# First version of a fused graph-aggregation and top-2 mixture-of-experts kernel with hand-placed semaphores

A Trainium2 kernel in raw Bass, reviewed for correctness before it was run.

## The reference

~~~python
import numpy as np
import jax
import jax.numpy as jnp
def _softmax(x, axis=-1):
    return jax.nn.softmax(x, axis=axis)
def _gelu(x):
    return jax.nn.gelu(x, approximate=True)
def _silu(x):
    return jax.nn.silu(x)
def _sigmoid(x):
    return jax.nn.sigmoid(x)
def _layernorm(x, axis=-1, eps=1e-05):
    m = jnp.mean(x, axis=axis, keepdims=True)
    v = jnp.var(x, axis=axis, keepdims=True)
    return (x - m) / jnp.sqrt(v + eps)
def _scatter_add(tgt, idx, src, axis=0):
    return tgt.at[idx].add(src)
def _segment_sum(src, seg, n):
    return jax.ops.segment_sum(src, seg, n)
kernel_name = 'mk_adj_ffn_d1_adj_r2_0ff995'
def setup_inputs(seed: int=0):
    np.random.seed(seed)
    _w = jnp.asarray
    def _rec_inputs():
        import jax
        import jax.numpy as jnp
        _gk = jax.random.key(seed)
        x = -0.0002928 + 1 * jax.random.normal(jax.random.fold_in(_gk, 1), (4096, 128), jnp.float32)
        _w = (1.0 + jnp.arange(4096, dtype=jnp.float32)) ** (-0.5)
        _w = _w / _w.mean()
        _pij = jnp.clip(0.00390625 * _w[:, None] * _w[None, :], 0.0, 1.0)
        _a = jax.random.uniform(jax.random.fold_in(_gk, 2), (4096, 4096)) < _pij
        _a = jnp.logical_or(_a, jnp.eye(4096, dtype=bool))
        _af = _a.astype(jnp.float32)
        _af = _af * jax.random.uniform(jax.random.fold_in(_gk, 3), (4096, 4096), jnp.float32, 0.05, 6.10351e-05)
        adj = _af
        return (x, adj)
    x, adj = _rec_inputs()
    def _L0_gnn_setup():
        import jax, jax.numpy as jnp
        import numpy as np
        N_NODES = 8192
        D_FEAT = 128
        key = jax.random.key(seed)
        k1, k2, k3 = jax.random.split(key, 3)
        x = jax.random.normal(k1, (N_NODES, D_FEAT), dtype=jnp.float32)
        adj_matrix = jax.random.uniform(k2, (N_NODES, N_NODES), dtype=jnp.float32) / N_NODES
        W = jax.random.normal(k3, (D_FEAT, D_FEAT), dtype=jnp.float32) / np.sqrt(D_FEAT)
        b = jnp.zeros((D_FEAT,), dtype=jnp.float32)
        return {'x': x, 'adj_matrix': adj_matrix, 'W': W, 'b': b}
    _L0_gnn_all = _L0_gnn_setup()
    _L0_gnn_in = {k: v for k, v in _L0_gnn_all.items() if k in ('W', 'b')}
    del _L0_gnn_all
    def _L0_ffn_setup():
        import jax, jax.numpy as jnp
        import numpy as np
        D_IN, D_HID, D_OUT = (128, 256, 128)
        N_EXPERTS, TOP_K = (64, 2)
        B, S = (8, 2048)
        key = jax.random.key(seed)
        ks = jax.random.split(key, 8)
        scale_in = 1.0 / np.sqrt(D_IN)
        scale_hid = 1.0 / np.sqrt(D_HID)
        return {'x': jax.random.normal(ks[0], (B, S, D_IN), dtype=jnp.float32), 'Wr': jax.random.uniform(ks[1], (D_IN, N_EXPERTS), jnp.float32, -scale_in, scale_in), 'br': jax.random.uniform(ks[2], (N_EXPERTS,), jnp.float32, -scale_in, scale_in), 'W1': jax.random.uniform(ks[3], (N_EXPERTS, D_IN, D_HID), jnp.float32, -scale_in, scale_in), 'b1': jax.random.uniform(ks[4], (N_EXPERTS, D_HID), jnp.float32, -scale_in, scale_in), 'W2': jax.random.uniform(ks[5], (N_EXPERTS, D_HID, D_OUT), jnp.float32, -scale_hid, scale_hid), 'b2': jax.random.uniform(ks[6], (N_EXPERTS, D_OUT), jnp.float32, -scale_hid, scale_hid)}
    _L0_ffn_all = _L0_ffn_setup()
    _L0_ffn_in = {k: v for k, v in _L0_ffn_all.items() if k in ('Wr', 'br', 'W1', 'b1', 'W2', 'b2')}
    del _L0_ffn_all
    return {'x': x, 'adj': adj, 'L0_gnn_W': _L0_gnn_in['W'], 'L0_gnn_b': _L0_gnn_in['b'], 'L0_ffn_Wr': _L0_ffn_in['Wr'], 'L0_ffn_br': _L0_ffn_in['br'], 'L0_ffn_W1': _L0_ffn_in['W1'], 'L0_ffn_b1': _L0_ffn_in['b1'], 'L0_ffn_W2': _L0_ffn_in['W2'], 'L0_ffn_b2': _L0_ffn_in['b2']}
def reference(x, adj, L0_gnn_W, L0_gnn_b, L0_ffn_Wr, L0_ffn_br, L0_ffn_W1, L0_ffn_b1, L0_ffn_W2, L0_ffn_b2):
    import jax
    import jax.numpy as jnp
    def _L0_gnn_ref(x, adj_matrix, W, b):
        import jax, jax.numpy as jnp
        import numpy as np
        N_NODES = 8192
        D_FEAT = 128
        h = jnp.einsum('nd,ed->ne', x, W) + b
        return jnp.matmul(adj_matrix, h)
    def _L0_ffn_ref(x, Wr, br, W1, b1, W2, b2):
        import jax, jax.numpy as jnp
        import numpy as np
        D_IN, D_HID, D_OUT = (128, 256, 128)
        N_EXPERTS, TOP_K = (64, 2)
        B, S = (8, 2048)
        Bx, Sx, D = x.shape
        xf = x.reshape(-1, D)
        T = xf.shape[0]
        E = Wr.shape[1]
        logits = xf @ Wr + br
        topk_logits, topk_idx = jax.lax.top_k(logits, TOP_K)
        gates = jax.nn.softmax(topk_logits, axis=1)
        combine = jnp.zeros((T, E), xf.dtype).at[jnp.arange(T)[:, None], topk_idx].add(gates)
        out = jnp.zeros((T, W2.shape[-1]), xf.dtype)
        for e in range(E):
            h = jax.nn.relu(xf @ W1[e] + b1[e])
            y = h @ W2[e] + b2[e]
            out = out + combine[:, e:e + 1] * y
        return out.reshape(Bx, Sx, -1)
    x = x + _L0_gnn_ref(_layernorm(x, axis=-1), adj, L0_gnn_W, L0_gnn_b)
    x = x + _L0_ffn_ref(_layernorm(x, axis=-1)[None], L0_ffn_Wr, L0_ffn_br, L0_ffn_W1, L0_ffn_b1, L0_ffn_W2, L0_ffn_b2)[0]
    return x
_drawn_inputs = setup_inputs
def setup_inputs(seed=0):
    import zlib
    import numpy as np
    out = dict(_drawn_inputs(seed))
    spreads = {'L0_gnn_b': (0.0, 0.1)}
    factors = {'L0_ffn_b1': 3.983}
    for name, (base, spread) in spreads.items():
        noise = np.random.default_rng([zlib.crc32(name.encode()), seed]).standard_normal(out[name].shape)
        drawn = base * np.exp(spread * noise) if base else spread * noise
        out[name] = jnp.asarray(drawn.astype(out[name].dtype))
    for name, factor in factors.items():
        out[name] = (out[name] * factor).astype(out[name].dtype)
    return out
~~~

## The kernel

A first version; none has passed the check yet.

The kernel computes the whole block in one launch: layernorm and linear layer, dense adjacency product with residual, a second layernorm, top-2 routing over 64 experts, and the expert FFNs with their gated sum. Node features stay in SBUF while the adjacency streams through eight slots, and each chunk is routed in the gaps between the next chunk's matmuls. Rows are scattered in DRAM into 128-row blocks that each belong to one expert. The block loop then loads only the weights its block needs and scatters the results back per (choice, token) pair. The five engines run separate programs tied by counting semaphores, with the first-phase statistics, transposes and projections pipelined in groups of eight tiles.

~~~python
import concourse.bass as bass
from concourse import mybir
from contextlib import ExitStack
P = 128
N = 4096
D = 128
HID = 256
E = 64
K = 2
EPS = 1e-5
R_STEPS = 36
TILES = N // P
TPC = 4
CHUNK = TPC * P
CHUNKS = N // CHUNK
SLOTS = 8
CPS = TILES // SLOTS
GROUP = 8
BLOCKS = (N * K + E * (P - 1)) // P + 1
TURN = 8
PAIR = 2
ROWS = BLOCKS * P
RW = D + 2
WCOLS = HID + HID // P * D + HID // P
C_ID, C_TRI, C_IOTA, C_DEST, C_BLK = 0, P, 2 * P, 2 * P + E, 2 * P + E + K * TILES
C_COLS = C_BLK + 1
TURNS = BLOCKS // TURN
assert BLOCKS == 128 and BLOCKS % TURN == 0
def gnn_moe(nc, x, adj_t, w_t, b, w_router, b_router, w_experts, b2, consts, out):
    F32, BF16 = mybir.dt.float32, mybir.dt.bfloat16
    I32, U32 = mybir.dt.int32, mybir.dt.uint32
    ALU, ACT, AX = mybir.AluOpType, mybir.ActivationFunctionType, mybir.AxisListType
    rows_dram = nc.dram_tensor("dispatched_rows", [ROWS, RW], F32)
    pair_out = nc.dram_tensor("pair_out", [K * N, D], F32)
    with ExitStack() as ctx:
        def sb(name, shape, dt=F32):
            return ctx.enter_context(nc.sbuf_tensor(name, shape, dt))
        def ps(name, shape=(P, 512)):
            return ctx.enter_context(nc.psum_tensor(name, list(shape), F32))
        def sem(name):
            return ctx.enter_context(nc.semaphore(name))
        cst = sb("cst", [P, C_COLS])
        ident = cst[:, C_ID:C_ID + P]
        iota_e = cst[:, C_IOTA:C_IOTA + E]
        block_start = cst[:, C_BLK:C_BLK + 1]
        tri = sb("tri", [P, P], BF16)
        ones = sb("ones", [P, P], BF16)
        eps = sb("eps", [P, 1])
        spare = sb("spare", [1, 1])
        wt = sb("wt", [P, D])
        b_bc = sb("b_bc", [P, D])
        wr = sb("wr", [P, E])
        br_bc = sb("br_bc", [P, E])
        b2_sb = sb("b2_sb", [2 * E, D])
        zeros = sb("zeros", [P, 16 * RW])
        x_sb = sb("x_sb", [P, TILES, D])
        h_sb = sb("h_sb", [P, TILES, D])
        adj_sb = sb("adj_sb", [P, SLOTS, CPS, CHUNK])
        xn_t = sb("xn_t", [P, 2, P])
        h_stats = sb("h_stats", [P, TILES, 6])
        h_mv = sb("h_mv", [P, TILES, 2])
        h_rstd = sb("h_rstd", [P, TILES])
        h_sd = sb("h_sd", [P, TILES])
        agg_t = sb("agg_t", [P, CHUNK])
        stats = sb("stats", [P, TPC, 6])
        mv = sb("mv", [P, TPC, 2])
        sd = sb("sd", [P, TPC])
        rstd = sb("rstd", [P, TPC])
        xln = sb("xln", [P, TPC, D])
        xln_t = sb("xln_t", [P, CHUNK])
        logits = sb("logits", [P, TPC, E])
        top = sb("top", [P, TPC, 8])
        top_at = sb("top_at", [P, TPC, 8], U32)
        top_f = sb("top_f", [P, K, TPC])
        gap = sb("gap", [P, TPC])
        ex = sb("ex", [P, TPC])
        exp1 = sb("exp1", [P, TPC])
        gates = sb("gates", [P, K, TPC])
        onehot = sb("onehot", [P, K, TPC, E])
        chosen = sb("chosen", [P, TPC, E], BF16)
        weighted = sb("weighted", [P, K, TPC, E])
        combine = sb("combine", [P, TPC, E])
        combine_t = sb("combine_t", [P, CHUNK // 2])
        rank = sb("rank", [P, TPC, E])
        slot_a = sb("slot_a", [P, TPC, E])
        slot_b = sb("slot_b", [P, TPC, E])
        slot_k = sb("slot_k", [P, K, TPC])
        slot_of = sb("slot_of", [P, CHUNKS, K, TPC], U32)
        count = sb("count", [P, E])
        count_n = sb("count_n", [P, E])
        room = sb("room", [P, E])
        room_n = sb("room_n", [P, E])
        room_i = sb("room_i", [P, 2, E], I32)
        added = sb("added", [P, E])
        ends = sb("ends", [P, E])
        given = sb("given", [P, 1])
        shift = sb("shift", [P, E])
        shift_n = sb("shift_n", [P, E])
        shift_d = sb("shift_d", [P, E])
        opened = sb("opened", [P, E])
        zero_e = sb("zero_e", [P, E])
        le = sb("le", [P, E])
        le_n = sb("le_n", [P, 1])
        le_m = sb("le_m", [P, 1])
        expert_of = sb("expert_of", [P, 1])
        expert_row = sb("expert_row", [1, BLOCKS], I32)
        rows_sb = sb("rows_sb", [P, CHUNKS, K, TPC, RW])
        xb = sb("xb", [P, TURN // PAIR, PAIR, RW])
        wb = sb("wb", [P, TURN, WCOLS])
        xb_t = sb("xb_t", [P, 2, P])
        hid_t = sb("hid_t", [P, 2, HID // P, P])
        y_sb = sb("y_sb", [P, TURN, D])
        y_to = sb("y_to", [P, TURN], U32)
        pairs_sb = adj_sb[:, :, :, :].rearrange("p s c n -> p (s c n)")[:, 0:K * TILES * D].rearrange(
            "p (k t d) -> p k t d", k=K, d=D)
        acc = [ps(f"acc{i}") for i in range(2)]
        bank = [ps(f"bank{i}") for i in range(6)]
        agg_ps, xlnt_ps, logit_ps, rank_ps, combt_ps, bias_ps = bank
        consts_in, x_in = sem("consts_in"), [sem(f"x_in{g}") for g in range(TILES // GROUP)]
        small_ready = sem("small_ready")
        adj_in = [sem(f"adj_in{s}") for s in range(SLOTS)]
        adj_used = sem("adj_used")
        zeros_set, rows_zeroed = sem("zeros_set"), sem("rows_zeroed")
        h_step, h_var, h_sqrt, xn_ready = sem("h_step"), sem("h_var"), sem("h_sqrt"), sem("xn_ready")
        xnt_done, xnt_copied, h_done, h_ready = sem("xnt_done"), sem("xnt_copied"), sem("h_done"), sem("h_ready")
        agg_copied, agg_back = sem("agg_copied"), sem("agg_back")
        r_step, var_ready, sd_ready = sem("r_step"), sem("var_ready"), sem("sd_ready")
        xln_ready, xlnt_done, xlnt_copied = sem("xln_ready"), sem("xlnt_done"), sem("xlnt_copied")
        logits_done, gap_ready, ex_ready = sem("logits_done"), sem("gap_ready"), sem("ex_ready")
        chosen_ready, rank_done, combine_ready = sem("chosen_ready"), sem("rank_done"), sem("combine_ready")
        combt_done, combt_copied, bias_done = sem("combt_done"), sem("combt_copied"), sem("bias_done")
        bias_added, rows_copied, slots_ready, gates_set = (
            sem("bias_added"), sem("rows_copied"), sem("slots_ready"), sem("gates_set"))
        dispatched = sem("dispatched")
        experts_turned, experts_known = sem("experts_turned"), sem("experts_known")
        xb_in = [sem(f"xb_in{s}") for s in range(TURN // PAIR)]
        xb_free = sem("xb_free")
        wb_in = [sem(f"wb_in{s}") for s in range(TURN)]
        xbt_done, xbt_copied, hid_done, hid_ready = sem("xbt_done"), sem("xbt_copied"), sem("hid_done"), sem("hid_ready")
        y_done, y_ready = sem("y_done"), sem("y_ready")
        y_out = [sem(f"y_out{s}") for s in range(TURN)]
        pairs_in = [sem(f"pairs_in{i}") for i in range(CHUNKS)]
        f_step, out_ready, stored = sem("f_step"), sem("out_ready"), sem("stored")
        block = ctx.enter_context(nc.Block())
        @block.sync
        def _(sp):
            xv = x.rearrange("(t p) d -> p t d", p=P)
            sp.dma_start(cst[:, :], consts).then_inc(consts_in, 16)
            for g in range(TILES // GROUP):
                sp.dma_start(x_sb[:, g * GROUP:(g + 1) * GROUP, :], xv[:, g * GROUP:(g + 1) * GROUP, :]).then_inc(x_in[g], 16)
                if g == 0:
                    sp.dma_start(wt[:, :], w_t).then_inc(consts_in, 16)
                    sp.dma_start(b_bc[:, :], b.rearrange("(o d) -> o d", o=1).to_broadcast([P, D])).then_inc(consts_in, 16)
            for s in range(SLOTS):
                sp.dma_start(adj_sb[:, s, :, :], adj_t[0, :, s * CPS:(s + 1) * CPS, :]).then_inc(adj_in[s], 16)
            sp.dma_start(wr[:, :], w_router).then_inc(consts_in, 16)
            sp.dma_start(br_bc[:, :], b_router.rearrange("(o d) -> o d", o=1).to_broadcast([P, E])).then_inc(consts_in, 16)
            for half in range(2):
                sp.dma_start(b2_sb[half * E:(half + 1) * E, :], b2).then_inc(consts_in, 16)
            rows_z = rows_dram.ap().rearrange("(z p r) c -> z p (r c)", p=P, r=16)
            def load_chunk(j, zero_part):
                for s in range(SLOTS):
                    sp.wait_ge(adj_used, (j - 1) * SLOTS + s + 1)
                    sp.dma_start(adj_sb[:, s, :, :], adj_t[bass.ds(j, 1), :, s * CPS:(s + 1) * CPS, :].rearrange(
                        "o p c n -> p (o c) n")).then_inc(adj_in[s], 16)
                    if zero_part is not None and s % 2 == 1 and s < 7:
                        z = zero_part * 3 + s // 2
                        if z < rows_z.shape[0]:
                            if z == 0:
                                sp.wait_ge(zeros_set, 1)
                            sp.dma_start(rows_z[z], zeros[:, :]).then_inc(rows_zeroed, 16)
            for j in range(1, 4):
                load_chunk(j, j - 1)
            with sp.Fori(4, CHUNKS) as j:
                load_chunk(j, None)
            sp.wait_ge(dispatched, 16 * CHUNKS * K * TPC)
            sp.wait_ge(experts_known, 1)
            rows_v = rows_dram.ap().rearrange("(l u p) c -> l p u c", u=PAIR, p=P)
            def load_turn(i):
                for m in range(TURN):
                    n = TURN * i + m
                    first = isinstance(i, int)
                    if m % PAIR == 0:
                        if not first:
                            sp.wait_ge(xb_free, (TURN // PAIR) * (i - 1) + m // PAIR + 1)
                        sp.dma_start(xb[:, m // PAIR, :, :], rows_v[bass.ds((TURN // PAIR) * i + m // PAIR, 1), :, :, :].rearrange(
                            "o p u c -> p (o u) c")).then_inc(xb_in[m // PAIR], 16)
                    e = sp.value_load(expert_row[0:1, bass.ds(n, 1)], min_val=0, max_val=E - 1)
                    if not first:
                        sp.wait_ge(y_done, n - TURN + 1)
                    sp.dma_start(wb[:, m, :], w_experts[bass.ds(e, 1), :, :].rearrange("o p c -> p (o c)")).then_inc(wb_in[m], 16)
            load_turn(0)
            with sp.Fori(1, TURNS) as i:
                load_turn(i)
            for m in range(TURN):
                sp.wait_ge(y_out[m], 16 * TURNS)
            pv = pair_out.ap().rearrange("(k t p) d -> p k t d", k=K, p=P)
            for c in range(CHUNKS):
                ts = slice(c * TPC, (c + 1) * TPC)
                for k in range(K):
                    sp.dma_start(pairs_sb[:, k, ts, :], pv[:, k, ts, :]).then_inc(pairs_in[c], 16)
            ov = out.rearrange("(t p) d -> p t d", p=P)
            for c in range(CHUNKS):
                ts = slice(c * TPC, (c + 1) * TPC)
                sp.wait_ge(out_ready, c + 1)
                sp.dma_start(ov[:, ts, :], x_sb[:, ts, :]).then_inc(stored, 16)
            sp.wait_ge(stored, 16 * CHUNKS)
        @block.gpsimd
        def _(pool):
            pool.memset(zeros[:, :], 0.0).then_inc(zeros_set, 1)
            pool.wait_ge(rows_zeroed, 16 * 8)
            for j in range(CHUNKS):
                pool.wait_ge(slots_ready, j + 1)
                pool.wait_ge(gates_set, j + 1)
                pool.wait_ge(rows_copied, j + 1)
                for k in range(K):
                    for q in range(TPC):
                        pool.indirect_dma_start(
                            out=rows_dram[:, :], out_offset=bass.IndirectOffsetOnAxis(ap=slot_of[:, j, k, q:q + 1], axis=0),
                            in_=rows_sb[:, j, k, q, :], in_offset=None, bounds_check=ROWS - 1,
                            oob_is_err=False).then_inc(dispatched, 16)
            last_pair = pool.to_reg(K * N - 1)
            with pool.Fori(0, TURNS) as i:
                for m in range(TURN):
                    pool.wait_ge(y_ready, TURN * i + m + 1)
                    pool.indirect_dma_start(
                        out=pair_out[:, :], out_offset=bass.IndirectOffsetOnAxis(ap=y_to[:, m:m + 1], axis=0),
                        in_=y_sb[:, m, :], in_offset=None, bounds_check=last_pair,
                        oob_is_err=False).then_inc(y_out[m], 16)
        @block.scalar
        def _(act):
            act.wait_ge(small_ready, 1)
            for c in range(TILES):
                if c % GROUP == 0:
                    g = c // GROUP
                    gs = slice(g * GROUP, (g + 1) * GROUP)
                    act.wait_ge(h_var, g + 1)
                    act.activation(h_sd[:, gs], h_mv[:, gs, 1], ACT.Sqrt, bias=eps[:, 0:1]).then_inc(h_sqrt, 1)
                act.wait_ge(xnt_done, c + 1)
                if c >= 2:
                    act.wait_ge(h_done, c - 1)
                act.copy(xn_t[:, c % 2, :], bank[c % 2][:, 0:P]).then_inc(xnt_copied, 1)
            def chunk(j, par):
                act.wait_ge(adj_used, SLOTS * (j + 1))
                act.copy(agg_t[:, :], acc[par][:, :]).then_inc(agg_copied, 1)
                act.wait_ge(var_ready, j + 1)
                act.activation(sd[:, :], mv[:, :, 1], ACT.Sqrt, bias=eps[:, 0:1]).then_inc(sd_ready, 1)
                act.wait_ge(xlnt_done, j + 1)
                act.copy(xln_t[:, :], xlnt_ps[:, :]).then_inc(xlnt_copied, 1)
                act.copy(rows_sb[:, bass.ds(j, 1), 0, :, 0:D], xln[:, :, :].rearrange("p (o q) d -> p o q d", o=1))
                act.copy(rows_sb[:, bass.ds(j, 1), 1, :, 0:D], xln[:, :, :].rearrange("p (o q) d -> p o q d", o=1)).then_inc(rows_copied, 1)
                act.wait_ge(gap_ready, j + 1)
                act.activation(ex[:, :], gap[:, :], ACT.Exp).then_inc(ex_ready, 1)
                act.wait_ge(combt_done, j + 1)
                act.copy(combine_t[:, :], combt_ps[:, 0:CHUNK // 2]).then_inc(combt_copied, 1)
            with act.Fori(0, CHUNKS // 2) as jj:
                for par in range(2):
                    chunk(2 * jj + par, par)
            def relu_turn(i):
                for m in range(TURN):
                    n = TURN * i + m
                    act.wait_ge(wb_in[m], 16 * (i + 1))
                    act.wait_ge(hid_done, n + 1)
                    if not isinstance(n, int) or n >= 2:
                        act.wait_ge(y_done, n - 1)
                    for f in range(HID // P):
                        last = act.activation(hid_t[:, m % 2, f, :], bank[2 + m % 2][:, f * P:(f + 1) * P], ACT.Relu,
                                              bias=wb[:, m, WCOLS - HID // P + f:WCOLS - HID // P + f + 1])
                    last.then_inc(hid_ready, 1)
            relu_turn(0)
            with act.Fori(1, TURNS) as i:
                relu_turn(i)
        @block.vector
        def _(dve):
            dve.wait_ge(consts_in, 16)
            dve.tensor_copy(tri[:, :], cst[:, C_TRI:C_TRI + P])
            dve.memset(ones[:, :], 1.0)
            dve.memset(eps[:, :], EPS).then_inc(small_ready, 1)
            for t in (count, room, shift, zero_e, expert_of, given):
                last = dve.memset(t[:, :], 0.0)
            for j in range(CHUNKS):
                last = dve.tensor_copy(rows_sb[:, j, :, :, D + 1], cst[:, C_DEST:C_DEST + K * TILES].rearrange(
                    "p (k j q) -> p k j q", k=K, q=TPC)[:, :, j, :])
            last.then_inc(small_ready, 1)
            steps = [0]
            def step(ins):
                steps[0] += 1
                ins.then_inc(h_step, 1)
            def settled():
                dve.wait_ge(h_step, steps[0])
            def h_tile_stats(c):
                step(dve.bn_stats(h_stats[:, c, :], x_sb[:, c, :]))
            def h_finish(c):
                dve.wait_ge(h_done, c + 1)
                dve.tensor_tensor(h_sb[:, c, :], bank[4 + c % 2][:, 0:D], b_bc[:, :], ALU.add).then_inc(h_ready, 1)
            for g in range(TILES // GROUP):
                dve.wait_ge(x_in[g], 16)
                if g == 1:
                    dve.wait_ge(consts_in, 48)
                for i in range(GROUP):
                    h_tile_stats(g * GROUP + i)
                    if g:
                        h_finish((g - 1) * GROUP + i)
                settled()
                for i in range(GROUP):
                    last = dve.bn_aggr(h_mv[:, g * GROUP + i, :], h_stats[:, g * GROUP + i, :])
                last.then_inc(h_var, 1)
                dve.wait_ge(h_sqrt, g + 1)
                gs = slice(g * GROUP, (g + 1) * GROUP)
                step(dve.reciprocal(h_rstd[:, gs], h_sd[:, gs]))
                settled()
                for i in range(GROUP):
                    c = g * GROUP + i
                    dve.tensor_scalar(h_sb[:, c, :], x_sb[:, c, :], h_mv[:, c, 0:1], h_rstd[:, c:c + 1],
                                      ALU.subtract, ALU.mult).then_inc(xn_ready, 1)
            for c in range(TILES - GROUP, TILES):
                h_finish(c)
            dve.wait_ge(consts_in, 7 * 16)
            with dve.Fori(0, CHUNKS) as j:
                done = [0]
                def rstep(ins):
                    done[0] += 1
                    ins.then_inc(r_step, 1)
                def rsettled():
                    dve.wait_ge(r_step, R_STEPS * j + done[0])
                def bc(t):
                    return t[:, :].rearrange("p (o e) -> p o e", o=1).to_broadcast([P, TPC, E])
                def carry_wait():
                    dve.tensor_copy(spare[0:1, 0:1], cst[0:1, 0:1])
                x1 = x_sb[:, bass.ds(TPC * j, TPC), :]
                dve.wait_ge(agg_back, j + 1)
                rstep(dve.tensor_tensor(x1, agg_ps[:, :].rearrange("p (q d) -> p q d", d=D), x1, ALU.add))
                rsettled()
                carry_wait()
                for q in range(TPC):
                    last = dve.bn_stats(stats[:, q, :], x_sb[:, bass.ds(TPC * j + q, 1), :])
                rstep(last)
                rsettled()
                carry_wait()
                for q in range(TPC):
                    last = dve.bn_aggr(mv[:, q, :], stats[:, q, :])
                last.then_inc(var_ready, 1)
                dve.wait_ge(sd_ready, j + 1)
                rstep(dve.reciprocal(rstd[:, :], sd[:, :]))
                rsettled()
                dve.wait_ge(rows_copied, j)
                for q in range(TPC):
                    last = dve.tensor_scalar(xln[:, q:q + 1, :], x_sb[:, bass.ds(TPC * j + q, 1), :], mv[:, q, 0:1],
                                             rstd[:, q:q + 1], ALU.subtract, ALU.mult)
                last.then_inc(xln_ready, 1)
                dve.wait_ge(logits_done, j + 1)
                rstep(dve.tensor_tensor(logits[:, :, :], logit_ps[:, 0:TPC * E].rearrange("p (q e) -> p q e", e=E),
                                        bc(br_bc), ALU.add))
                rsettled()
                carry_wait()
                for q in range(TPC):
                    last = dve.max(top[:, q, :], logits[:, q, :])
                rstep(last)
                rsettled()
                carry_wait()
                for q in range(TPC):
                    last = dve.max_index(top_at[:, q, :], top[:, q, :], logits[:, q, :])
                rstep(last)
                dve.tensor_tensor(gap[:, :], top[:, :, 1], top[:, :, 0], ALU.subtract).then_inc(gap_ready, 1)
                rsettled()
                rstep(dve.tensor_copy(top_f[:, :, :], top_at[:, :, 0:K].rearrange("p q k -> p k q")))
                rsettled()
                for k in range(K):
                    last = dve.tensor_tensor(
                        onehot[:, k, :, :], bc(iota_e),
                        top_f[:, k, :].rearrange("p (q o) -> p q o", o=1).to_broadcast([P, TPC, E]), ALU.is_equal)
                rstep(last)
                rsettled()
                dve.tensor_tensor(chosen[:, :, :], onehot[:, 0, :, :], onehot[:, 1, :, :], ALU.add).then_inc(chosen_ready, 1)
                dve.wait_ge(ex_ready, j + 1)
                rstep(dve.tensor_scalar_add(exp1[:, :], ex[:, :], 1.0))
                rsettled()
                rstep(dve.reciprocal(gates[:, 0, :], exp1[:, :]))
                rsettled()
                rstep(dve.tensor_tensor(gates[:, 1, :], ex[:, :], gates[:, 0, :], ALU.mult))
                rsettled()
                dve.tensor_copy(rows_sb[:, bass.ds(j, 1), :, :, D], gates[:, :, :].rearrange(
                    "p (o k) q -> p o k q", o=1)).then_inc(gates_set, 1)
                for k in range(K):
                    last = dve.tensor_tensor(
                        weighted[:, k, :, :], onehot[:, k, :, :],
                        gates[:, k, :].rearrange("p (q o) -> p q o", o=1).to_broadcast([P, TPC, E]), ALU.mult)
                rstep(last)
                rsettled()
                dve.tensor_tensor(combine[:, :, :], weighted[:, 0, :, :], weighted[:, 1, :, :], ALU.add).then_inc(combine_ready, 1)
                dve.wait_ge(rank_done, j + 1)
                rstep(dve.tensor_tensor(rank[:, :, :], rank_ps[:, 0:TPC * E].rearrange("p (q e) -> p q e", e=E), bc(count), ALU.add))
                rstep(dve.tensor_tensor(count_n[:, :], rank_ps[:, TPC * E:(TPC + 1) * E], count[:, :], ALU.add))
                rsettled()
                rstep(dve.tensor_copy(count[:, :], count_n[:, :]))
                rstep(dve.tensor_scalar_add(room_i[:, 0, :], count_n[:, :], float(P - 1)))
                rsettled()
                rstep(dve.tensor_scalar(room_i[:, 1, :], room_i[:, 0, :], -P, None, ALU.bitwise_and))
                rsettled()
                rstep(dve.tensor_copy(room_n[:, :], room_i[:, 1, :]))
                rstep(dve.tensor_tensor(slot_a[:, :, :], rank[:, :, :], bc(room), ALU.is_ge))
                rsettled()
                rstep(dve.tensor_tensor(added[:, :], room_n[:, :], room[:, :], ALU.subtract))
                rsettled()
                rstep(dve.tensor_tensor_scan(ends[:, :], added[:, :], zero_e[:, :], given[:, 0:1], ALU.add, ALU.add))
                rsettled()
                rstep(dve.tensor_tensor(shift_n[:, :], ends[:, :], room_n[:, :], ALU.subtract))
                rstep(dve.tensor_copy(given[:, :], ends[:, E - 1:E]))
                rstep(dve.tensor_copy(room[:, :], room_n[:, :]))
                rsettled()
                rstep(dve.tensor_tensor(shift_d[:, :], shift_n[:, :], shift[:, :], ALU.subtract))
                rsettled()
                rstep(dve.tensor_tensor(slot_b[:, :, :], slot_a[:, :, :], bc(shift_d), ALU.mult))
                rstep(dve.tensor_tensor(slot_a[:, :, :], rank[:, :, :], bc(shift), ALU.add))
                rsettled()
                rstep(dve.tensor_tensor(rank[:, :, :], slot_a[:, :, :], slot_b[:, :, :], ALU.add))
                rsettled()
                for k in range(K):
                    last = dve.tensor_tensor(weighted[:, k, :, :], onehot[:, k, :, :], rank[:, :, :], ALU.mult)
                rstep(last)
                rsettled()
                rstep(dve.reduce_sum(slot_k[:, :, :], weighted[:, :, :, :], axis=AX.X))
                rsettled()
                dve.tensor_copy(slot_of[:, bass.ds(j, 1), :, :], slot_k[:, :, :].rearrange(
                    "p (o k) q -> p o k q", o=1)).then_inc(slots_ready, 1)
                rstep(dve.scalar_tensor_tensor(opened[:, :], added[:, :], 0.0, shift_d[:, :], ALU.is_gt, ALU.mult))
                rsettled()
                rstep(dve.tensor_tensor(shift_n[:, :], opened[:, :], shift[:, :], ALU.add))
                rsettled()
                rstep(dve.tensor_copy(shift[:, :], shift_n[:, :]))
                rstep(dve.tensor_scalar(le[:, :], ends[:, :], block_start, 0.0, ALU.is_le, ALU.add, accum_out=le_n[:, :]))
                rsettled()
                rstep(dve.scalar_tensor_tensor(le_m[:, :], le_n[:, :], float(E), le_n[:, :], ALU.is_lt, ALU.mult))
                rsettled()
                rstep(dve.tensor_tensor(expert_of[:, :], expert_of[:, :], le_m[:, :], ALU.add))
                dve.wait_ge(bias_done, j + 1)
                dve.tensor_tensor(x1, bias_ps[:, :].rearrange("p (q d) -> p q d", d=D), x1, ALU.add).then_inc(bias_added, 1)
                rsettled()
                assert done[0] == R_STEPS, done[0]
            dve.wait_ge(r_step, R_STEPS * CHUNKS)
            dve.wait_ge(experts_turned, 1)
            dve.tensor_copy(expert_row[0:1, :], logit_ps[0:1, 0:BLOCKS]).then_inc(experts_known, 1)
            def copy_t(n, m):
                dve.wait_ge(xbt_done, n + 1)
                if not isinstance(n, int) or n >= 2:
                    dve.wait_ge(hid_done, n - 1)
                dve.tensor_copy(xb_t[:, m % 2, :], bank[m % 2][:, 0:P]).then_inc(xbt_copied, 1)
            def scale_turn(i, first, last):
                for m in range(TURN):
                    n = TURN * i + m
                    if not last or m + 2 < TURN:
                        copy_t(n + 2, m)
                    if m % PAIR == 0:
                        dve.wait_ge(xb_in[m // PAIR], 16 * (i + 1))
                        if not first:
                            for u in range(PAIR):
                                dve.wait_ge(y_out[m + u], 16 * i)
                        dve.tensor_scalar(y_to[:, m:m + PAIR], xb[:, m // PAIR, :, D + 1], -1.0, float(K * N), ALU.mult, ALU.add)
                    dve.wait_ge(y_done, n + 1)
                    dve.tensor_scalar(y_sb[:, m, :], bank[4 + m % 2][:, 0:D], xb[:, m // PAIR, m % PAIR, D:D + 1], None,
                                      ALU.mult).then_inc(y_ready, 1)
                    if m % PAIR == PAIR - 1:
                        dve.engine_nop().then_inc(xb_free, 1)
            copy_t(0, 0)
            copy_t(1, 1)
            scale_turn(0, True, False)
            with dve.Fori(1, TURNS - 1) as i:
                scale_turn(i, False, False)
            scale_turn(TURNS - 1, False, True)
            for c in range(CHUNKS):
                ts = slice(c * TPC, (c + 1) * TPC)
                dve.wait_ge(pairs_in[c], 16 * K)
                dve.tensor_tensor(x_sb[:, ts, :], x_sb[:, ts, :], pairs_sb[:, 0, ts, :], ALU.add).then_inc(f_step, 1)
                dve.wait_ge(f_step, c + 1)
                dve.tensor_tensor(x_sb[:, ts, :], x_sb[:, ts, :], pairs_sb[:, 1, ts, :], ALU.add).then_inc(out_ready, 1)
        @block.tensor
        def _(pe):
            def accumulate(s, bank_acc):
                for i in range(CPS):
                    c = s * CPS + i
                    last = pe.matmul(bank_acc[:, :], h_sb[:, c, :], adj_sb[:, s, i, :], start=(c == 0), stop=(c == TILES - 1))
                last.then_inc(adj_used, 1)
            pe.wait_ge(consts_in, 16)
            for c in range(TILES + 3):
                if c < TILES:
                    pe.wait_ge(xn_ready, c + 1)
                    pe.transpose(bank[c % 2][:, 0:P], h_sb[:, c, :], ident).then_inc(xnt_done, 1)
                if c == 0:
                    pe.wait_ge(consts_in, 48)
                if 1 <= c <= TILES:
                    t = c - 1
                    pe.wait_ge(xnt_copied, t + 1)
                    if t >= 2:
                        pe.wait_ge(h_ready, t - 1)
                    pe.matmul(bank[4 + t % 2][:, 0:D], xn_t[:, t % 2, :], wt[:, :], start=True, stop=True).then_inc(h_done, 1)
                if c >= 3:
                    t = c - 3
                    pe.wait_ge(h_ready, t + 1)
                    if t % CPS == 0:
                        pe.wait_ge(adj_in[t // CPS], 16)
                    last = pe.matmul(acc[0][:, :], h_sb[:, t, :], adj_sb[:, t // CPS, t % CPS, :], start=(t == 0), stop=(t == TILES - 1))
                    if t % CPS == CPS - 1:
                        last.then_inc(adj_used, 1)
            def back(j):
                pe.wait_ge(agg_copied, j + 1)
                for q in range(TPC):
                    last = pe.transpose(agg_ps[:, q * P:(q + 1) * P], agg_t[:, q * P:(q + 1) * P], ident)
                last.then_inc(agg_back, 1)
            def turn_rows(j):
                pe.wait_ge(xln_ready, j + 1)
                for q in range(TPC):
                    last = pe.transpose(xlnt_ps[:, q * P:(q + 1) * P], xln[:, q, :], ident)
                last.then_inc(xlnt_done, 1)
            def route(j):
                pe.wait_ge(xlnt_copied, j + 1)
                for q in range(TPC):
                    last = pe.matmul(logit_ps[:, q * E:(q + 1) * E], xln_t[:, q * P:(q + 1) * P], wr[:, :], start=True, stop=True)
                last.then_inc(logits_done, 1)
            def count_ranks(j):
                pe.wait_ge(chosen_ready, j + 1)
                for q in range(TPC + 1):
                    for r in range(min(q + 1, TPC)):
                        last = pe.matmul(rank_ps[:, q * E:(q + 1) * E], (tri if r == q else ones)[:, :], chosen[:, r, :],
                                         start=(r == 0), stop=(r == min(q, TPC - 1)))
                last.then_inc(rank_done, 1)
            def turn_combine(j):
                pe.wait_ge(combine_ready, j + 1)
                for h in range(TPC // 2):
                    last = pe.transpose(combt_ps[:, h * P:(h + 1) * P], combine[:, 2 * h:2 * h + 2, :].rearrange(
                        "p q e -> p (q e)"), ident)
                last.then_inc(combt_done, 1)
            def second_bias(j):
                pe.wait_ge(combt_copied, j + 1)
                for q in range(TPC):
                    last = pe.matmul(bias_ps[:, q * D:(q + 1) * D], combine_t[q % 2 * E:(q % 2 + 1) * E, q // 2 * P:(q // 2 + 1) * P],
                                     b2_sb[q % 2 * E:(q % 2 + 1) * E, :], start=True, stop=True)
                last.then_inc(bias_done, 1)
            pieces = {0: back, 2: turn_rows, 3: route, 5: count_ranks, 6: turn_combine, 7: second_bias}
            def chunk(j, par):
                for s in range(SLOTS):
                    pe.wait_ge(adj_in[s], 16 * (j + 1))
                    accumulate(s, acc[par])
                    if s in pieces:
                        pieces[s](j - 1)
            pe.wait_ge(consts_in, 7 * 16)
            pe.wait_ge(small_ready, 2)
            with pe.Fori(0, (CHUNKS - 2) // 2) as jj:
                chunk(2 * jj + 1, 1)
                chunk(2 * jj + 2, 0)
            chunk(CHUNKS - 1, 1)
            for s in sorted(pieces):
                pieces[s](CHUNKS - 1)
            pe.wait_ge(r_step, R_STEPS * CHUNKS)
            pe.matmul(logit_ps[0:1, 0:BLOCKS], expert_of[:, 0:1], ident, start=True, stop=True).then_inc(experts_turned, 1)
            def turn_block(i, m):
                n = TURN * i + m
                if m % PAIR == 0:
                    pe.wait_ge(xb_in[m // PAIR], 16 * (i + 1))
                pe.transpose(bank[m % 2][:, 0:P], xb[:, m // PAIR, m % PAIR, 0:D], ident).then_inc(xbt_done, 1)
            def first_layer(i, m):
                n = TURN * i + m
                pe.wait_ge(wb_in[m], 16 * (i + 1))
                pe.wait_ge(xbt_copied, n + 1)
                for f in range(HID // P):
                    last = pe.matmul(bank[2 + m % 2][:, f * P:(f + 1) * P], wb[:, m, f * P:(f + 1) * P], xb_t[:, m % 2, :],
                                     start=True, stop=True)
                last.then_inc(hid_done, 1)
            def second_layer(i, m):
                n = TURN * i + m
                pe.wait_ge(hid_ready, n + 1)
                if not isinstance(n, int) or n >= 2:
                    pe.wait_ge(y_ready, n - 1)
                for f in range(HID // P):
                    last = pe.matmul(bank[4 + m % 2][:, 0:D], hid_t[:, m % 2, f, :], wb[:, m, HID + f * D:HID + (f + 1) * D],
                                     start=(f == 0), stop=(f == HID // P - 1))
                last.then_inc(y_done, 1)
            def expert_turn(i, last):
                for m in range(TURN):
                    if not last or m + 2 < TURN:
                        turn_block(i + (m + 2) // TURN, (m + 2) % TURN)
                    if not last or m + 1 < TURN:
                        first_layer(i + (m + 1) // TURN, (m + 1) % TURN)
                    second_layer(i, m)
            pe.wait_ge(experts_known, 1)
            turn_block(0, 0)
            turn_block(0, 1)
            first_layer(0, 0)
            expert_turn(0, False)
            with pe.Fori(1, TURNS - 1) as i:
                expert_turn(i, False)
            expert_turn(TURNS - 1, True)
def kernel(x, adj, L0_gnn_W, L0_gnn_b, L0_ffn_Wr, L0_ffn_br, L0_ffn_W1, L0_ffn_b1, L0_ffn_W2, L0_ffn_b2):
    import numpy as np
    import concourse.bacc as bacc
    from concourse.bass_utils import run_bass_kernel_spmd
    adj_t = np.asarray(adj).reshape(CHUNKS, CHUNK, TILES, P).transpose(0, 3, 2, 1)
    w1 = np.asarray(L0_ffn_W1)
    w2 = np.asarray(L0_ffn_W2).reshape(E, HID // P, P, D).transpose(0, 2, 1, 3).reshape(E, P, HID // P * D)
    b1 = np.asarray(L0_ffn_b1).reshape(E, HID // P, P).transpose(0, 2, 1)
    consts = np.zeros((P, C_COLS), np.float32)
    consts[:, C_ID:C_ID + P] = np.eye(P)
    consts[:, C_TRI:C_TRI + P] = np.triu(np.ones((P, P)), 1)
    consts[:, C_IOTA:C_IOTA + E] = np.arange(E)
    consts[:, C_DEST:C_BLK] = K * N - (np.arange(K * TILES)[None, :] * P + np.arange(P)[:, None])
    consts[:, C_BLK] = np.arange(P) * P
    ins = {
        "x": x, "adj_t": adj_t, "w_t": np.asarray(L0_gnn_W).T, "b": L0_gnn_b, "w_router": L0_ffn_Wr,
        "b_router": L0_ffn_br, "w_experts": np.concatenate([w1, w2, b1], axis=2), "b2": L0_ffn_b2, "consts": consts,
    }
    ins = {name: np.ascontiguousarray(a) for name, a in ins.items()}
    nc = bacc.Bacc("TRN2", target_bir_lowering=False, num_devices=1)
    F32 = mybir.dt.float32
    args = {name: nc.dram_tensor(name, a.shape, F32, kind="ExternalInput").ap() for name, a in ins.items()}
    out = nc.dram_tensor("out", [N, D], F32, kind="ExternalOutput").ap()
    gnn_moe(nc, **args, out=out)
    r = run_bass_kernel_spmd(nc, [ins], core_ids=[0])
    return r.results[0]["out"]
~~~

## The check

The check is the build for the chip, then a run in the instruction-level simulator with its race detector on. The run must end, and the outputs must be finite and agree with the reference within bounds. The ways it can end:

A. it passes
B. a data race: two accesses to the same memory (SBUF, PSUM or DRAM) that nothing orders, a PSUM bank conflict among them
C. a semaphore race: a wait that different increments can meet, or an increment or clear that is not ordered with a wait and can change what the wait sees
D. deadlock or hang: instructions wait on each other for ever, whether the build finds the cycle, the simulator stops, or the run times out
E. NaN or inf turns up in an output or on the way
F. wrong values: finite, but they differ from the reference by more than the check allows
G. a read of memory that was never written or still holds another tile's data, or an access out of bounds
H. the build refuses the kernel: no space, an operand or instruction that the hardware rules do not allow, or a check of the builder such as low-precision accumulation
I. the chip stops the program with an error

## The review, before the run

**Least trusted place: the first phase, where DVE, PE and ACT hand tiles round in groups of eight.**

DVE, group 0: it takes statistics of tiles 0–7, gets `h_sqrt` from ACT, and writes the normalised tiles. Each write ends in `.then_inc(xn_ready, 1)`, so `xn_ready` reaches 8.

DVE, group 1: for each `i` it issues `h_tile_stats(8 + i)` and, because of `if g:`, `h_finish(i)`. That begins with `dve.wait_ge(h_done, c + 1)`. The last of these, `h_finish(7)`, needs `h_done >= 8`. Only after this loop come `h_var`, the reciprocal and the ninth `xn_ready` increment.

PE: iteration `c` first does `pe.wait_ge(xn_ready, c + 1)` and transposes tile `c`. Only then does it run the projection of tile `t = c - 1`, which increments `h_done`.
- At c = 7 the projection of tile 6 brings `h_done` to 7.
- At c = 8 PE waits for `xn_ready >= 9` before it may project tile 7.

So the projection of tile 7, the eighth `h_done`, sits behind the ninth `xn_ready`. The ninth `xn_ready` sits behind `h_finish(7)`, which needs the eighth `h_done`.

ACT cannot break the cycle. It copies tile 7 and then stops at `act.wait_ge(h_var, 2)`, which DVE signals only after the same `h_finish` loop. No other instruction increments `xn_ready` or `h_done`. The TensorE page of the Trainium skill allows only weight loads to be pulled ahead and keeps matmuls in program order, so the queue gives no escape. The one-tile skew in PE's loop crosses a group boundary that DVE treats as closed.

SP stalls too, after its initial loads: its chunk-1 load waits on `adj_used`, and PE has not run all four matmuls of slot 0 before it stops.

**Second doubt: `consts_in`.** Seven DMAs share it, with waits at 16, 48 and 112. The later DMAs are issued without any wait, so the first two thresholds can be reached by increments of other transfers. The DMA page of the Trainium skill warns of exactly this for two transfers in flight on one semaphore. A strict detector could report it before the stall. The other reused load slots have their own semaphores or wait only for a total.

**Checked and found sound**
- SBUF: about 196 KB per partition, under the roughly 208 KiB usable. PSUM: two `acc` plus six `bank` tensors fill exactly eight banks.
- Transpose banks: PE reuses `bank[c % 2]` only after waiting `xnt_copied >= c - 1` one iteration earlier.
- Projection banks: reuse is guarded by `pe.wait_ge(h_ready, t - 1)`.
- `acc`: chunk j + 2 writes after `back(j)` has waited on `agg_copied`.
- `r_step`: counting the calls gives 36 per trip, matching `R_STEPS` and the assertion.
- Zeroing: three calls give z = 0..7, eight DMAs, matching `rows_zeroed` at 128. Dispatch is 64 scatters against 1024.
- Slots: ranks below the old `room` use the old `shift`, later ones use `ends - room_n`. At most 127 blocks are used out of 128.
- `expert_of`: earlier blocks add 0, and blocks not yet opened count 64, which `is_lt` turns into 0.
- Padding rows: they hold zero, so `y_to` is 8192, one past `last_pair`, and the scatter drops them. Every real pair row is written once.
- Layouts of `adj_t`, `w_t`, `w_experts` and `C_DEST` agree with their consumers.
- `pairs_sb` reuses `adj_sb` only after all `y_out` totals.
- Numerics: matmuls carrying data are fp32. The bf16 rank matmul carries only 0 and 1, accumulated in fp32.

The counts force the cycle on every run, independent of data or timing. Only a build refusal or an earlier race report could come before it.

A 2%, B 3%, C 6%, D 83%, E 1%, F 1%, G 1%, H 3%, I 0%

Forecast: D

## The result

The version failed with a semaphore race.

~~~text
SemaphoreRace: DVE (I-1140) waits for semaphore $100 consts_in >= 16, which can be met by SP (I-52) (incremented it to 16) and also by SP (I-55) (incremented it to 48): on hardware the wait may pass after either.
~~~

## The repair

A later version passed the same check. Against the failing version:

~~~diff
--- before.py
+++ after.py
@@ -51,7 +51,7 @@
         b_bc = sb("b_bc", [P, D])
         wr = sb("wr", [P, E])
         br_bc = sb("br_bc", [P, E])
-        b2_sb = sb("b2_sb", [2 * E, D])
+        b2_sb = sb("b2_sb", [2 * E, 2, D])
         zeros = sb("zeros", [P, 16 * RW])
         x_sb = sb("x_sb", [P, TILES, D])
         h_sb = sb("h_sb", [P, TILES, D])
@@ -84,6 +84,7 @@
         rank = sb("rank", [P, TPC, E])
         slot_a = sb("slot_a", [P, TPC, E])
         slot_b = sb("slot_b", [P, TPC, E])
+        slot_c = sb("slot_c", [P, TPC, E])
         slot_k = sb("slot_k", [P, K, TPC])
         slot_of = sb("slot_of", [P, CHUNKS, K, TPC], U32)
         count = sb("count", [P, E])
@@ -116,11 +117,12 @@
         acc = [ps(f"acc{i}") for i in range(2)]
         bank = [ps(f"bank{i}") for i in range(6)]
         agg_ps, xlnt_ps, logit_ps, rank_ps, combt_ps, bias_ps = bank
-        consts_in, x_in = sem("consts_in"), [sem(f"x_in{g}") for g in range(TILES // GROUP)]
+        consts_in, gnn_w_in, router_w_in = sem("consts_in"), sem("gnn_w_in"), sem("router_w_in")
+        x_in = [sem(f"x_in{g}") for g in range(TILES // GROUP)]
         small_ready = sem("small_ready")
         adj_in = [sem(f"adj_in{s}") for s in range(SLOTS)]
         adj_used = sem("adj_used")
-        zeros_set, rows_zeroed = sem("zeros_set"), sem("rows_zeroed")
+        b2_zeroed, zeros_set, rows_zeroed = sem("b2_zeroed"), sem("zeros_set"), sem("rows_zeroed")
         h_step, h_var, h_sqrt, xn_ready = sem("h_step"), sem("h_var"), sem("h_sqrt"), sem("xn_ready")
         xnt_done, xnt_copied, h_done, h_ready = sem("xnt_done"), sem("xnt_copied"), sem("h_done"), sem("h_ready")
         agg_copied, agg_back = sem("agg_copied"), sem("agg_back")
@@ -149,14 +151,15 @@
             for g in range(TILES // GROUP):
                 sp.dma_start(x_sb[:, g * GROUP:(g + 1) * GROUP, :], xv[:, g * GROUP:(g + 1) * GROUP, :]).then_inc(x_in[g], 16)
                 if g == 0:
-                    sp.dma_start(wt[:, :], w_t).then_inc(consts_in, 16)
-                    sp.dma_start(b_bc[:, :], b.rearrange("(o d) -> o d", o=1).to_broadcast([P, D])).then_inc(consts_in, 16)
+                    sp.dma_start(wt[:, :], w_t).then_inc(gnn_w_in, 16)
+                    sp.dma_start(b_bc[:, :], b.rearrange("(o d) -> o d", o=1).to_broadcast([P, D])).then_inc(gnn_w_in, 16)
             for s in range(SLOTS):
                 sp.dma_start(adj_sb[:, s, :, :], adj_t[0, :, s * CPS:(s + 1) * CPS, :]).then_inc(adj_in[s], 16)
-            sp.dma_start(wr[:, :], w_router).then_inc(consts_in, 16)
-            sp.dma_start(br_bc[:, :], b_router.rearrange("(o d) -> o d", o=1).to_broadcast([P, E])).then_inc(consts_in, 16)
+            sp.dma_start(wr[:, :], w_router).then_inc(router_w_in, 16)
+            sp.dma_start(br_bc[:, :], b_router.rearrange("(o d) -> o d", o=1).to_broadcast([P, E])).then_inc(router_w_in, 16)
+            sp.wait_ge(b2_zeroed, 1)
             for half in range(2):
-                sp.dma_start(b2_sb[half * E:(half + 1) * E, :], b2).then_inc(consts_in, 16)
+                sp.dma_start(b2_sb[half * E:(half + 1) * E, half, :], b2).then_inc(router_w_in, 16)
             rows_z = rows_dram.ap().rearrange("(z p r) c -> z p (r c)", p=P, r=16)
             def load_chunk(j, zero_part):
                 for s in range(SLOTS):
@@ -207,6 +210,7 @@
             sp.wait_ge(stored, 16 * CHUNKS)
         @block.gpsimd
         def _(pool):
+            pool.memset(b2_sb[:, :, :], 0.0).then_inc(b2_zeroed, 1)
             pool.memset(zeros[:, :], 0.0).then_inc(zeros_set, 1)
             pool.wait_ge(rows_zeroed, 16 * 8)
             for j in range(CHUNKS):
@@ -219,14 +223,12 @@
                             out=rows_dram[:, :], out_offset=bass.IndirectOffsetOnAxis(ap=slot_of[:, j, k, q:q + 1], axis=0),
                             in_=rows_sb[:, j, k, q, :], in_offset=None, bounds_check=ROWS - 1,
                             oob_is_err=False).then_inc(dispatched, 16)
-            last_pair = pool.to_reg(K * N - 1)
-            with pool.Fori(0, TURNS) as i:
-                for m in range(TURN):
-                    pool.wait_ge(y_ready, TURN * i + m + 1)
-                    pool.indirect_dma_start(
-                        out=pair_out[:, :], out_offset=bass.IndirectOffsetOnAxis(ap=y_to[:, m:m + 1], axis=0),
-                        in_=y_sb[:, m, :], in_offset=None, bounds_check=last_pair,
-                        oob_is_err=False).then_inc(y_out[m], 16)
+            for n in range(BLOCKS):
+                m = n % TURN
+                pool.wait_ge(y_ready, n + 1)
+                pool.indirect_dma_start(
+                    out=pair_out[:, :], out_offset=bass.IndirectOffsetOnAxis(ap=y_to[:, m:m + 1], axis=0),
+                    in_=y_sb[:, m, :], in_offset=None, bounds_check=K * N - 1, oob_is_err=False).then_inc(y_out[m], 16)
         @block.scalar
         def _(act):
             act.wait_ge(small_ready, 1)
@@ -296,7 +298,7 @@
             for g in range(TILES // GROUP):
                 dve.wait_ge(x_in[g], 16)
                 if g == 1:
-                    dve.wait_ge(consts_in, 48)
+                    dve.wait_ge(gnn_w_in, 32)
                 for i in range(GROUP):
                     h_tile_stats(g * GROUP + i)
                     if g:
@@ -315,7 +317,7 @@
                                       ALU.subtract, ALU.mult).then_inc(xn_ready, 1)
             for c in range(TILES - GROUP, TILES):
                 h_finish(c)
-            dve.wait_ge(consts_in, 7 * 16)
+            dve.wait_ge(router_w_in, 4 * 16)
             with dve.Fori(0, CHUNKS) as j:
                 done = [0]
                 def rstep(ins):
@@ -411,9 +413,9 @@
                 rstep(dve.tensor_tensor(shift_d[:, :], shift_n[:, :], shift[:, :], ALU.subtract))
                 rsettled()
                 rstep(dve.tensor_tensor(slot_b[:, :, :], slot_a[:, :, :], bc(shift_d), ALU.mult))
-                rstep(dve.tensor_tensor(slot_a[:, :, :], rank[:, :, :], bc(shift), ALU.add))
-                rsettled()
-                rstep(dve.tensor_tensor(rank[:, :, :], slot_a[:, :, :], slot_b[:, :, :], ALU.add))
+                rstep(dve.tensor_tensor(slot_c[:, :, :], rank[:, :, :], bc(shift), ALU.add))
+                rsettled()
+                rstep(dve.tensor_tensor(rank[:, :, :], slot_c[:, :, :], slot_b[:, :, :], ALU.add))
                 rsettled()
                 for k in range(K):
                     last = dve.tensor_tensor(weighted[:, k, :, :], onehot[:, k, :, :], rank[:, :, :], ALU.mult)
@@ -482,11 +484,8 @@
                 last.then_inc(adj_used, 1)
             pe.wait_ge(consts_in, 16)
             for c in range(TILES + 3):
-                if c < TILES:
-                    pe.wait_ge(xn_ready, c + 1)
-                    pe.transpose(bank[c % 2][:, 0:P], h_sb[:, c, :], ident).then_inc(xnt_done, 1)
                 if c == 0:
-                    pe.wait_ge(consts_in, 48)
+                    pe.wait_ge(gnn_w_in, 32)
                 if 1 <= c <= TILES:
                     t = c - 1
                     pe.wait_ge(xnt_copied, t + 1)
@@ -501,6 +500,9 @@
                     last = pe.matmul(acc[0][:, :], h_sb[:, t, :], adj_sb[:, t // CPS, t % CPS, :], start=(t == 0), stop=(t == TILES - 1))
                     if t % CPS == CPS - 1:
                         last.then_inc(adj_used, 1)
+                if c < TILES:
+                    pe.wait_ge(xn_ready, c + 1)
+                    pe.transpose(bank[c % 2][:, 0:P], h_sb[:, c, :], ident).then_inc(xnt_done, 1)
             def back(j):
                 pe.wait_ge(agg_copied, j + 1)
                 for q in range(TPC):
@@ -531,9 +533,9 @@
                 last.then_inc(combt_done, 1)
             def second_bias(j):
                 pe.wait_ge(combt_copied, j + 1)
-                for q in range(TPC):
-                    last = pe.matmul(bias_ps[:, q * D:(q + 1) * D], combine_t[q % 2 * E:(q % 2 + 1) * E, q // 2 * P:(q // 2 + 1) * P],
-                                     b2_sb[q % 2 * E:(q % 2 + 1) * E, :], start=True, stop=True)
+                for h in range(TPC // 2):
+                    last = pe.matmul(bias_ps[:, 2 * h * D:2 * (h + 1) * D], combine_t[:, h * P:(h + 1) * P],
+                                     b2_sb[:, :, :].rearrange("p h d -> p (h d)"), start=True, stop=True)
                 last.then_inc(bias_done, 1)
             pieces = {0: back, 2: turn_rows, 3: route, 5: count_ranks, 6: turn_combine, 7: second_bias}
             def chunk(j, par):
@@ -542,7 +544,7 @@
                     accumulate(s, acc[par])
                     if s in pieces:
                         pieces[s](j - 1)
-            pe.wait_ge(consts_in, 7 * 16)
+            pe.wait_ge(router_w_in, 4 * 16)
             pe.wait_ge(small_ready, 2)
             with pe.Fori(0, (CHUNKS - 2) // 2) as jj:
                 chunk(2 * jj + 1, 1)
~~~

## Which parts matter

Each of these was run through the same check:

- only the part of the repair at lines 54 to 87 (from `b2_sb = sb("b2_sb", [2 * E, D])`) of the failing version: was refused by the build ("AssertionError: in_.size() = 8192, out.size() = 16384 in_.shape = (64, 128), out.shape = (64, 2, 128) /   line 616, in kernel: gnn_moe(nc, **args, out=out) /   line 146, in gnn_moe: @block.sync")
- only the part of the repair at lines 119 to 123 (from `consts_in, x_in = sem("consts_in"), [sem(f"x_in{g}") for g in range(TI`) of the failing version: failed with a semaphore race, as before
- the repair without its part at lines 152 to 229 (from `sp.dma_start(wt[:, :], w_t).then_inc(consts_in, 16)`) of the failing version: was refused by the build ("AssertionError: in_.size() = 8192, out.size() = 16384 in_.shape = (64, 128), out.shape = (64, 2, 128) /   line 617, in kernel: gnn_moe(nc, **args, out=out) /   line 147, in gnn_moe: @block.sync")
- the repair without its part at lines 299 to 318 (from `dve.wait_ge(consts_in, 48)`) of the failing version: deadlocked ("DeadlockException: Deadlock detected! / simulate(): machine quiescent with 21 timeline(s) still parked — deadlock: /   core 0 I-1342: parked on SemWait { wait: SyncWait { sync_type: semaphore, id: 124, ant_name: Some("xnt_done"), wait_mode: sem_ge_imm, wait_value: Some(4), wait_reg: None }, receive_overhead_ns: 4 }")
- the repair without its part at lines 414 to 489 (from `rstep(dve.tensor_tensor(slot_a[:, :, :], rank[:, :, :], bc(shift), ALU`) of the failing version: deadlocked ("DeadlockException: Deadlock detected! / simulate(): machine quiescent with 18 timeline(s) still parked — deadlock: /   core 0 I-1337: parked on SemWait { wait: SyncWait { sync_type: semaphore, id: 124, ant_name: Some("xnt_done"), wait_mode: sem_ge_imm, wait_value: Some(2), wait_reg: None }, receive_overhead_ns: 8 }")
- the repair without its part at lines 504 to 545 (from `def back(j):`) of the failing version: was refused by the build ("AssertionError: matmul output free dimension mismatch: expected 256 (rhs free dimension), but got 128 /   line 478, in gnn_moe: @block.tensor /   line 547, in _: chunk(2 * jj + 1, 1)")

## Why

**The fault.** SP raises one semaphore, `consts_in`, with seven DMAs: `cst`, `wt`, `b_bc`, `wr`, `br_bc` and two halves of `b2_sb`. Each adds 16, so the total is 112. SP issues `cst` first, then feature group 0, then `wt` and `b_bc`, with no wait between them.

DVE begins with `dve.wait_ge(consts_in, 16)` and then copies the triangle out of `cst`. The wait is meant to say that `cst` has landed, but 16 only says that sixteen increments have arrived from any of the seven transfers.

The tool names that wait: `consts_in >= 16` can be met by I-52, which brought it to 16, and by I-55, which brought it to 48. Counting SP's DMAs in code order, and assuming consecutive numbering, I-52 is the `cst` load, I-53 feature group 0, I-54 `wt` and I-55 `b_bc`. The value 48, the third increment, fits. Nothing orders the `b_bc` increment after DVE's wait.

By the same reading, PE's wait at 16 and both waits at 48 are also short of the total. Only the two waits for `7 * 16` need every transfer.

**What removes it.** The repair leaves `consts_in` to the `cst` load alone. It moves `wt` and `b_bc` to `gnn_w_in`, awaited at 32, and the last four loads to `router_w_in`, awaited at 64. Every wait on these three now asks for the full total of its semaphore, so it cannot pass before its data. That is a cure.

The runs support this:
- Declaring the semaphores alone (lines 119 to 123) leaves the race as before.
- Without lines 299 to 318, DVE still waits for `consts_in >= 48`, which now stops at 16. DVE never reaches `h_finish(0)`. PE stops at c = 3 on `h_ready >= 1`, after three transposes, which fits the printed wait for `xnt_done` at 4.
- Without lines 414 to 489, PE keeps its wait for 48 after its first transpose, which fits the printed wait at 2.

In the last two the semaphore race is gone and a stale threshold hangs instead. The increments and the waits have to move together.

**The second fault.** PE's transposes also move to the end of each iteration. By reading, this is needed. In the failing order, iteration 8 waits for `xn_ready >= 9` before projecting tile 7. DVE gives the ninth `xn_ready` only after `h_finish(7)`, which waits for `h_done >= 8`, the projection of tile 7. No run isolates this: both printed deadlocks come from the leftover waits for 48.

**Unrelated to the message.** `slot_c`, the unrolled GpSimd loop with its immediate bound, and the zero-padded `b2_sb` with its wider matmul do not touch the named wait. The three build refusals come from applying the `b2_sb` change by halves and say nothing about the race. No run shown settles whether any of these changes is needed to pass. The semaphore split plus the transpose move, without the rest, was not run.

## On a chip

Harm is possible on a chip. The Trainium skill's DMA page says that the engines of a transfer finish independently and that transfers in flight on one semaphore can fill each other's count, with stale partitions observed in one test program. Here DVE could copy the triangle before all of `cst` had landed; no chip run of this kernel is shown.

## The review in hindsight

The review named the cause and chose another letter. Its second doubt says that `consts_in` is shared by seven DMAs with waits at 16, 48 and 112, and that a strict detector "could report it before the stall". It still gave C only 6%.

What went wrong is the ranking: "The counts force the cycle on every run" answers whether the kernel can finish, not which failure comes first. The code already settled the order. The wait for 16 is DVE's first instruction and the competing loads are issued unconditionally at SP's start, while the stall comes after eight tiles have been normalised by DVE and transposed by PE. The check runs a race detector, so the early unordered increment deserved the forecast.

The cycle itself follows from the code, and the repair reorders exactly those lines, though no run isolates it.

One supporting sentence is wrong: "PE has not run all four matmuls of slot 0 before it stops". With `CPS` equal to 4, PE runs tile 3's adjacency matmul at c = 6 and raises `adj_used` to 1, then stops at c = 8. SP therefore passes its first chunk-1 wait and stalls at the second. The cycle is unaffected.

## What to carry to other kernels

For every semaphore that several DMAs raise, add up its increments and compare the sum with each wait. A wait below the total of transfers that may be in flight together does not say which one has landed, so give each awaited group its own semaphore and wait for its full total. When such a semaphore is split, move every threshold with it: the runs show that a wait left at a count its semaphore no longer reaches hangs. When two faults are found, place them in time, because an early unordered wait can be reported before a later deadlock.
